# A change to a kernel

A Trainium2 kernel in Tile for eight cores. Each change is traced through the code before it is run; then its result is given, and at the end why.

## The inputs

From the reference program:

~~~python
kernel_name = 'mk_seq_postln_d2_jaxref_r4_5e042b'
~~~

The reference program's inputs, by name, type and shape, before any split over the cores:

~~~text
L0_attn_x: bfloat16 [8, 512, 256]
L0_attn_Wq: bfloat16 [256, 256]
L0_attn_bq: bfloat16 [256]
L0_attn_Wk: bfloat16 [256, 256]
L0_attn_bk: bfloat16 [256]
L0_attn_Wv: bfloat16 [256, 256]
L0_attn_bv: bfloat16 [256]
L0_attn_Wo: bfloat16 [256, 256]
L0_attn_bo: bfloat16 [256]
L0_attn_gamma: bfloat16 [256]
L0_attn_beta: bfloat16 [256]
L0_ffn_weight: bfloat16 [256, 256]
L1_attn_Wq: bfloat16 [256, 256]
L1_attn_Wkv: bfloat16 [128, 256]
L1_attn_Wproj: bfloat16 [256, 256]
L1_ffn_q_w: bfloat16 [1024, 256]
L1_ffn_k_w: bfloat16 [1024, 256]
L1_ffn_v_w: bfloat16 [64, 256, 128]
L1_ffn_o_w: bfloat16 [64, 128, 256]
L1_ffn_sel_v_w: bfloat16 [64, 256]
L1_ffn_sel_o_w: bfloat16 [64, 256]
L1_ffn_route_scale: bfloat16 [1]
~~~

## The kernel

This version passes the check below.

~~~python
import heapq
import math
from contextlib import ExitStack as _Stack
import ml_dtypes
import numpy as np
from concourse import mybir
BF = mybir.dt.bfloat16
F32 = mybir.dt.float32
ALU = mybir.AluOpType
ACT = mybir.ActivationFunctionType
AX = mybir.AxisListType
NT = 4
CORES = ("core_a", "core_b", "hbm")
def input_shard_spec():
    return {"L0_attn_x": (CORES, None, None)}
def _const_tables():
    ident = np.eye(128, dtype=np.float32)
    p = np.arange(128)
    even = ((p // 16) % 2 == 0).astype(np.float32)
    masks = np.stack([even, 1.0 - even], axis=1)
    theta = 1.0 / 10000.0 ** (np.arange(0, 16, 2, dtype=np.float32) / 16)
    fr = np.arange(512, dtype=np.float32)[:, None] * theta[None, :]
    cos = np.concatenate([np.cos(fr), np.cos(fr)], axis=1)
    sin = np.concatenate([-np.sin(fr), np.sin(fr)], axis=1)
    cs = np.concatenate([cos, sin], axis=1).reshape(NT, 128, 32).transpose(1, 0, 2).reshape(128, NT * 32)
    return np.concatenate([ident, masks, cs], axis=1).astype(ml_dtypes.bfloat16)
class _Plan:
    def __init__(self):
        self.free = {}
        self.begin(0.0)
    def begin(self, t):
        self.cur, self.end, self.last, self.top = t, {}, None, t
    def op(self, eng, dur):
        t = self.cur + (0.15 if self.last not in (None, eng) else 0.0)
        t = max(t, self.free.get(eng, 0.0)) + dur
        self.free[eng] = self.end[eng] = self.cur = t
        self.last = eng
        self.top = max(self.top, t)
class _Eng:
    def __init__(self, plan, eng, name):
        self._p, self._e, self._n = plan, eng, name
        self._rows = 128
    def _cost(self, m, a, k):
        aps = [v for v in list(a) + list(k.values()) if hasattr(v, "shape") and hasattr(v, "dtype")]
        out = k.get("out", a[0] if a else None)
        n = math.prod(out.shape[1:])
        if self._n == "T":
            rows = k["lhsT"].shape[0] if "lhsT" in k else 128
            extra = 0.108 if rows != self._rows else 0.0
            self._rows = rows
            return extra + max((0.83 if self._p.cur < 65 else 0.56) * n / 1000, 0.03)
        if self._n == "S":
            return (0.26 if hasattr(k.get("bias"), "shape") and hasattr(k.get("scale"), "shape") else 0.06) + 0.833 * n / 1000
        if self._n == "G":
            return 0.15 + 0.85 * n / 1000
        if m == "reciprocal":
            return 0.05 + 0.0066 * n
        if m in ("bn_stats", "tensor_reduce"):
            n = max(math.prod(v.shape[1:]) for v in aps)
        return 0.065 + (1.04 if any(v.dtype == F32 and math.prod(v.shape[1:]) > 8 for v in aps) else 0.52) * n / 1000
    def __getattr__(self, m):
        f = getattr(self._e, m)
        def call(*a, **k):
            self._p.op(self._n, self._cost(m, a, k))
            return f(*a, **k)
        return call
def kernel(tc, ins, outs):
    nc = tc.nc
    plan = _Plan()
    out = outs[0]
    ins = {k: v[tuple(slice(None) for _ in v.shape)] for k, v in ins.items()}
    V, S, G, T = (_Eng(plan, e, n) for e, n in ((nc.vector, "V"), (nc.scalar, "S"), (nc.gpsimd, "G"), (nc.tensor, "T")))
    Y, SQ, GQ = nc.sync, nc.scalar, nc.gpsimd
    consts_np = _const_tables()
    consts_d = nc.inline_tensor(consts_np, name="ktab")
    with (
        tc.sbuf_pool(name="persist", bufs=1) as pp,
        tc.sbuf_pool(name="work", bufs=2) as wp,
        tc.tile_pool(name="dscr", bufs=1, space=_dram()) as dp,
        _Stack() as stk2,
        _Stack() as ltk,
        _Stack() as stk,
        tc.tile_pool(name="psc", bufs=3, space=_psum()) as psc,
        tc.tile_pool(name="pmm", bufs=3, space=_psum()) as pmm,
        tc.tile_pool(name="poa", bufs=2, space=_psum()) as poa,
    ):
        e2 = stk2.enter_context(tc.tile_pool(name="mid", bufs=1))
        ep = stk.enter_context(tc.tile_pool(name="early", bufs=1))
        tok = {"mm": [0.0] * 3, "sc": [0.0] * 3, "p0": [0.0] * 5, "p0s": [0.0] * 4, "p1": [0.0] * 6, "acc": [0.0] * 2, "xg": [0.0] * 2, "wc0": [0.0] * 2, "wc1": [0.0] * 4}
        def take(r):
            t = min(tok[r]) if tok[r] else plan.cur
            if tok[r]:
                tok[r].remove(t)
            else:
                owed[r] = owed.get(r, 0) + 1
            plan.cur = max(plan.cur, t)
        owed = {}
        def give(r, n=1):
            for _ in range(n):
                if owed.get(r):
                    owed[r] -= 1
                else:
                    tok[r].append(plan.cur)
        def avail(r):
            while not tok[r] or min(tok[r]) > plan.cur + 0.3:
                yield max(0.25, min(tok[r]) - plan.cur) if tok[r] else 0.25
        def mm():
            take("mm")
            return pmm.tile([128, 512], F32, tag="mm", name="mm")
        def mmb():
            take("mm")
            return pmm.tile([128, 1024], BF, tag="mm", name="mmb")
        x_sb = ep.tile([128, NT, 256], BF, name="x_sb")
        Y.dma_start(out=x_sb[:], in_=ins["L0_attn_x"][0].rearrange("(n p) d -> p n d", p=128))
        consts = pp.tile([128, consts_np.shape[1]], BF, name="consts")
        SQ.dma_start(out=consts[:], in_=consts_d[:, :])
        ident = consts[:, 0:128]
        mask_e = consts[:, 128:129]
        mask_o = consts[:, 129:130]
        cs = consts[:, 130:].rearrange("p (n k) -> p n k", n=NT)
        def wload(name, eng, pool=None, tag=None):
            w = ins[name]
            kw = dict(tag=tag, bufs=2) if tag else {}
            t = (pool or ep).tile([128, w.shape[0] // 128, w.shape[1]], BF, name=name + "_sb", **kw)
            eng.dma_start(out=t[:], in_=w.rearrange("(k p) n -> p k n", p=128))
            return t
        wq0 = wload("L0_attn_Wq", Y)
        wk0 = wload("L0_attn_Wk", SQ)
        wv0 = wload("L0_attn_Wv", Y)
        with nc.allow_non_contiguous_dma(reason="small bias columns"):
            bq = ep.tile([128, 2, 1], BF, name="bq")
            Y.dma_start(out=bq[:], in_=ins["L0_attn_bq"].rearrange("(k p o) -> p k o", p=128, o=1))
            bk = ep.tile([128, 2, 1], BF, name="bk")
            Y.dma_start(out=bk[:], in_=ins["L0_attn_bk"].rearrange("(k p o) -> p k o", p=128, o=1))
        rows = ep.tile([128, 4, 256], BF, name="rows")
        G.memset(rows[:, 1, :], 0.0)
        GQ.dma_start(out=rows[0:1, 1, :], in_=ins["L0_attn_bo"].unsqueeze(0))
        bo_row = rows[:, 1, :]
        for j, nm in ((0, "L0_attn_bv"), (2, "L0_attn_gamma"), (3, "L0_attn_beta")):
            GQ.dma_start(out=rows[:, j, :], in_=ins[nm].unsqueeze(0).to_broadcast([128, 256]))
        bv_b, _, gam_b, bet_b = (rows[:, j, :] for j in range(4))
        rs_b = pp.tile([128, 1], BF, name="rs_b")
        GQ.dma_start(out=rs_b[:], in_=ins["L1_ffn_route_scale"].unsqueeze(0).to_broadcast([128, 1]))
        wo0 = wload("L0_attn_Wo", Y)
        wt_n = wload("L0_ffn_weight", SQ)
        wq1_n = wload("L1_attn_Wq", Y)
        wkv1_n = wload("L1_attn_Wkv", SQ)
        wp1_n = wload("L1_attn_Wproj", Y)
        sel_n = ep.tile([128, 256], BF, name="sel_n")
        Y.dma_start(out=sel_n[0:64, :], in_=ins["L1_ffn_sel_v_w"][:, :])
        Y.dma_start(out=sel_n[64:128, :], in_=ins["L1_ffn_sel_o_w"][:, :])
        qw_n = wload("L1_ffn_q_w", Y, wp, "xg")
        kw_n = wload("L1_ffn_k_w", Y, wp, "xg")
        vw = pp.tile([128, 64, 2, 128], BF, name="vw")
        vsrc = ins["L1_ffn_v_w"].rearrange("e (k p) n -> p e k n", p=128)
        for h in range(8):
            Y.dma_start(out=vw[:, 8 * h:8 * h + 8], in_=vsrc[:, 8 * h:8 * h + 8])
        SQ.preload_act_table_set("natural_log_exp_and_others")
        eps_t = pp.tile([128, 1], F32, name="eps_t")
        G.memset(eps_t[:], 1e-5)
        one_t = pp.tile([128, 1], F32, name="one_t")
        G.memset(one_t[:], 1.0)
        ones = pp.tile([128, 128], F32, name="ones")
        G.memset(ones[:], 1.0)
        ones_b = pp.tile([128, 128], BF, name="ones_b")
        G.memset(ones_b[:], 1.0)
        def tpose(dst_slices, src_slices, evac):
            n = len(src_slices)
            ps = mmb()
            for j, s in enumerate(src_slices):
                T.transpose(ps[:, 128 * j:128 * j + 128], s, ident)
            yield 0.0
            evac(dst_slices, ps[:, 0:128 * n])
            give("mm")
        def vcopy(o, i):
            V.tensor_copy(o, i)
        def scopy(o, i):
            S.copy(o, i)
        rden_all = pp.tile([128, NT, 40], F32, name="rden_all")
        xT = ep.tile([128, 2, 512], BF, name="xT")
        for c in range(2):
            for _ in tpose(xT[:, c, :], [x_sb[:, n, 128 * c:128 * c + 128] for n in range(NT)], vcopy):
                pass
        xb = ep.tile([128, NT, 256], F32, name="xb")
        q0T = ep.tile([128, 2, 512], BF, name="q0T")
        k0T = ep.tile([128, 2, 2, 512], BF, name="k0T")
        v0 = ep.tile([128, NT, 16, 17], BF, name="v0")
        G.memset(v0[:, :, :, 16:17], 1.0)
        for c in range(2):
            ps = mm()
            for k in range(2):
                T.matmul(ps[:], lhsT=wq0[:, k, 128 * c:128 * c + 128], rhs=xT[:, k, :], start=k == 0, stop=k == 1)
            S.activation(q0T[:, c, :], ps[:], ACT.Identity, bias=bq[:, c, :])
            give("mm")
            ps = mm()
            for k in range(2):
                T.matmul(ps[:], lhsT=wk0[:, k, 128 * c:128 * c + 128], rhs=xT[:, k, :], start=k == 0, stop=k == 1)
            V.tensor_scalar(out=k0T[:, c, 0, :], in0=ps[:], scalar1=bk[:, c, :], scalar2=mask_e, op0=ALU.add, op1=ALU.mult)
            V.tensor_scalar(out=k0T[:, c, 1, :], in0=ps[:], scalar1=bk[:, c, :], scalar2=mask_o, op0=ALU.add, op1=ALU.mult)
            give("mm")
        flags = set()
        def need(f):
            while f not in flags:
                yield 0.5
        def g_v0():
            for n in range(NT):
                yield from avail("mm")
                ps = mm()
                for k in range(2):
                    T.matmul(ps[:, 0:256], lhsT=xT[:, k, 128 * n:128 * n + 128], rhs=wv0[:, k, :], start=k == 0, stop=k == 1)
                yield 0.0
                V.tensor_tensor(out=v0[:, n, :, 0:16], in0=ps[:, 0:256].rearrange("p (h d) -> p h d", h=16),
                                in1=bv_b.rearrange("p (h d) -> p h d", h=16), op=ALU.add)
                give("mm")
                flags.add(("v0", n))
                yield 0.1
        def g_xb():
            for n in range(NT):
                G.tensor_tensor(out=xb[:, n], in0=x_sb[:, n], in1=bet_b, op=ALU.add)
                flags.add(("xb", n))
                yield 0.1
        ternT = e2.tile([128, 2, 256], BF, name="ternT")
        wqkv1T = e2.tile([128, 2, 384], BF, name="wqkv1T")
        wp1T = e2.tile([128, 2, 256], BF, name="wp1T")
        selT = e2.tile([128, 2, 128], BF, name="selT")
        qwT = e2.tile([128, 2, 1024], BF, name="qwT")
        kwT = e2.tile([128, 2, 1024], BF, name="kwT")
        tsc = pp.tile([128, 3], F32, name="tsc")
        def g_tern():
            wabs = ep.tile([128, 512], BF, tag="wabs", name="wabs")
            asum = ep.tile([128, 1], F32, name="asum")
            S.activation(wabs[:], wt_n[:].rearrange("p k n -> p (k n)"), ACT.Abs, accum_out=asum[:])
            yield 0.1
            yield from avail("mm")
            ps = mm()
            T.matmul(ps[:, 0:1], lhsT=ones[:], rhs=asum[:], start=True, stop=True)
            yield 0.0
            V.tensor_scalar(out=tsc[:, 0:1], in0=ps[:, 0:1], scalar1=1.0 / 65536.0, scalar2=1e-5, op0=ALU.mult, op1=ALU.max)
            give("mm")
            V.tensor_scalar(out=tsc[:, 1:2], in0=tsc[:, 0:1], scalar1=0.5, scalar2=None, op0=ALU.mult)
            V.tensor_scalar(out=tsc[:, 2:3], in0=tsc[:, 0:1], scalar1=-0.5, scalar2=None, op0=ALU.mult)
            yield 0.1
            tern = ep.tile([128, 2, 256], BF, name="tern")
            tneg = ep.tile([128, 2, 256], BF, tag="tneg", name="tneg")
            V.tensor_scalar(out=tneg[:], in0=wt_n[:], scalar1=tsc[:, 2:3], scalar2=None, op0=ALU.is_lt)
            V.tensor_scalar(out=tern[:], in0=wt_n[:], scalar1=tsc[:, 1:2], scalar2=None, op0=ALU.is_gt)
            V.tensor_tensor(out=tern[:], in0=tern[:], in1=tneg[:], op=ALU.subtract)
            yield 0.1
            for c in range(2):
                yield from avail("mm")
                yield from tpose(ternT[:, c, :], [tern[:, r, 128 * c:128 * c + 128] for r in range(2)], vcopy)
                yield 0.1
            flags.add("tern")
        def g_w1():
            for c in range(2):
                yield from avail("mm")
                yield from tpose(wqkv1T[:, c, :], [wq1_n[:, 0, 128 * c:128 * c + 128], wq1_n[:, 1, 128 * c:128 * c + 128],
                                        wkv1_n[:, 0, 128 * c:128 * c + 128]], vcopy)
                yield 0.1
            for c in range(2):
                yield from avail("mm")
                yield from tpose(wp1T[:, c, :], [wp1_n[:, r, 128 * c:128 * c + 128] for r in range(2)], vcopy)
                yield 0.1
            yield from avail("mm")
            yield from tpose(selT[:].rearrange("p c n -> p (c n)"), [sel_n[:, 0:128], sel_n[:, 128:256]], vcopy)
            flags.add("w1")
            yield 0.1
        def g_wqk():
            for dst, src in ((kwT, kw_n), (qwT, qw_n)):
                for c in range(2):
                    for r0 in (0, 4):
                        yield from avail("mm")
                        yield from tpose(dst[:, c, 128 * r0:128 * r0 + 512],
                              [src[:, r, 128 * c:128 * c + 128] for r in range(r0, r0 + 4)], vcopy)
                        yield 0.1
            flags.add("wqk")
        def ln_stats(src, sl):
            st = wp.tile([128, 6], F32, tag="st" + sl, bufs=2, name="st")
            V.bn_stats(st[:], src)
            mv = wp.tile([128, 2], F32, tag="mv" + sl, bufs=2, name="mv")
            V.bn_aggr(mv[:], st[:])
            rstd = wp.tile([128, 1], F32, tag="rstd" + sl, bufs=2, name="rstd")
            yield 0.0
            S.activation(rstd[:], mv[:, 1:2], ACT.Ln, bias=eps_t[:])
            S.activation(rstd[:], rstd[:], ACT.Exp, scale=-0.5)
            yield 0.0
            return mv, rstd
        def ln_apply(dst, src, mv, rstd):
            V.tensor_scalar(out=dst, in0=src, scalar1=mv[:, 0:1], scalar2=rstd[:], op0=ALU.subtract, op1=ALU.mult)
        def ln_apply_act(dst, src, mv, rstd, sl):
            nb = wp.tile([128, 1], F32, tag="nb" + sl, bufs=2, name="nb")
            V.tensor_scalar(out=nb[:], in0=mv[:, 0:1], scalar1=rstd[:], scalar2=-1.0, op0=ALU.mult, op1=ALU.mult)
            yield 0.0
            S.activation(dst, src, ACT.Identity, scale=rstd[:], bias=nb[:])
        def tr_tok(src, tag):
            t = wp.tile([128, 2, 128], BF, tag=tag, bufs=1, name=tag)
            yield from avail("mm")
            yield from tpose(t[:].rearrange("p c n -> p (c n)"), [src[:, 0:128], src[:, 128:256]], vcopy)
            return t
        k1T = e2.tile([128, NT, 128], BF, name="k1T")
        v1 = e2.tile([128, NT, 4, 17], BF, name="v1")
        G.memset(v1[:, :, :, 16:17], 1.0)
        qpad = [e2.tile([128, 4, 4, 32], BF, name=f"qpad{i}") for i in range(2)]
        kpad = [e2.tile([128, 4, 32], BF, name=f"kpad{i}") for i in range(2)]
        for i in range(2):
            G.memset(qpad[i][:], 0.0)
            G.memset(kpad[i][:], 0.0)
        x3 = pp.tile([128, NT, 256], F32, name="x3")
        x3T = pp.tile([128, 2, 512], BF, name="x3T")
        qfT = pp.tile([128, 8, 512], BF, name="qfT")
        kfT = pp.tile([128, 8, 512], BF, name="kfT")
        vf = pp.tile([128, NT, 8, 129], BF, name="vf")
        G.memset(vf[:, :, :, 128:129], 1.0)
        gT = pp.tile([128, 512], BF, name="gT")
        god = dp.tile([NT, 128, 128], BF, name="god")
        OFF = [0.0, 0.1, 0.2, 0.3]
        def g_exp0(i, p0, rg, sc, cnt):
            nk = i + 1
            S.activation(p0[:, rg, 0:nk, :], sc[:, 0:128 * nk].rearrange("p (j t) -> p j t", t=128), ACT.Exp, scale=0.25)
            give("sc")
            yield 0.0
            if rg == 3:
                G.affine_select(out=p0[:, :, i, :], in_=p0[:, :, i, :], pattern=[[0, 4], [1, 128]], compare_op=ALU.is_ge,
                                fill=0.0, base=0, channel_multiplier=-1)
                yield 0.0
                cnt[0] += 1
        def g_exp1(i, j, jj, p1, sc, cnt):
            S.activation(p1[:, jj].rearrange("p r t -> p (r t)"), sc[:], ACT.Exp, scale=0.25)
            give("sc")
            yield 0.0
            if j == i:
                pat, base, cm = [[0, 4], [1, 128]], 0, -1
            else:
                pat, base, cm = [[0, 4], [-1, 128]], -1, 1
            G.affine_select(out=p1[:, jj], in_=p1[:, jj], pattern=pat, compare_op=ALU.is_ge, fill=0.0, base=base,
                            channel_multiplier=cm)
            yield 0.0
            cnt[0] += 1
        slots = [0, 1, 2, 3]
        VOFF = 0.4
        def g_main(i):
            nk = i + 1
            p0s, cnt, off = {}, [0], OFF[i]
            if i:
                yield from need(("p0", i - 1))
            for c in range(2):
                for par in range(2):
                    pt = "p0" if i > 1 else "p0s"
                    yield from avail(pt)
                    take(pt)
                    p0 = ep.tile([128, 4, 4 if i > 1 else 2, 128], BF, tag=pt, bufs=5 if i > 1 else 4, name="p0")
                    p0s[c, par] = p0
                    for rg in range(4):
                        yield from avail("sc")
                        take("sc")
                        sc = psc.tile([128, 512], F32, tag="sc", name="sc")
                        for j in range(nk):
                            T.matmul(sc[:, 128 * j:128 * j + 128],
                                     lhsT=k0T[32 * rg:32 * rg + 32, c, par, 128 * j:128 * j + 128],
                                     rhs=q0T[32 * rg:32 * rg + 32, c, 128 * i:128 * i + 128],
                                     start=True, stop=True)
                        push(plan.cur, off, g_exp0(i, p0, rg, sc, cnt))
                        yield 0.0
            flags.add(("p0", i))
            yield 0.1
            yield from need(("v0", i))
            while cnt[0] < 4 or not slots:
                yield 0.2
            slot = slots.pop(0)
            sl = str(slot)
            yield from avail("mm")
            av = mm()
            for c in range(2):
                for par in range(2):
                    for rg in range(4):
                        h = c * 8 + rg * 2 + par
                        for j in range(nk):
                            T.matmul(av[:, 17 * h:17 * h + 17], lhsT=p0s[c, par][:, rg, j, :], rhs=v0[:, j, h, :],
                                     start=j == 0, stop=j == nk - 1)
            give(pt, 4)
            yield 0.1
            avv = av[:, 0:272].rearrange("p (h d) -> p h d", d=17)
            rd = rden_all[:, i, 0:16]
            V.reciprocal(rd.unsqueeze(2), avv[:, :, 16:17])
            o = wp.tile([128, 16, 16], BF, tag="oo" + sl, bufs=1, name="o0")
            V.tensor_tensor(out=o[:], in0=avv[:, :, 0:16], in1=rd.unsqueeze(2).to_broadcast([128, 16, 16]), op=ALU.mult)
            give("mm")
            yield 0.1
            yield from avail("mm")
            oT = yield from tr_tok(o[:].rearrange("p h d -> p (h d)"), "tT" + sl)
            yield 0.1
            yield from avail("mm")
            ps = mm()
            for k in range(2):
                T.matmul(ps[:, 0:256], lhsT=oT[:, k, :], rhs=wo0[:, k, :], start=k == 0, stop=False)
            T.matmul(ps[:, 0:256], lhsT=ones_b[:], rhs=bo_row, start=False, stop=True)
            yield 0.1
            mv, rstd = yield from ln_stats(ps[:, 0:256], sl)
            y = wp.tile([128, 256], F32, tag="bf" + sl, bufs=1, name="y0")
            V.scalar_tensor_tensor(out=y[:], in0=ps[:, 0:256], scalar=mv[:, 0:1], in1=gam_b, op0=ALU.subtract, op1=ALU.mult)
            give("mm")
            yield 0.1
            yield from need(("xb", i))
            pre = wp.tile([128, 256], F32, tag="pre" + sl, bufs=1, name="pre")
            V.scalar_tensor_tensor(out=pre[:], in0=y[:], scalar=rstd[:], in1=xb[:, i, :], op0=ALU.mult, op1=ALU.add)
            left_early()
            mv, rstd = yield from ln_stats(pre[:], sl)
            yield 0.1
            x1 = wp.tile([128, 256], BF, tag="xx" + sl, bufs=1, name="x1")
            ln_apply(x1[:], pre[:], mv, rstd)
            x1r = wp.tile([128, 256], F32, tag="xr" + sl, bufs=1, name="x1r")
            yield from ln_apply_act(x1r[:], pre[:], mv, rstd, sl)
            yield 0.1
            yield from avail("mm")
            x1T = yield from tr_tok(x1[:], "tT" + sl)
            yield from need("tern")
            yield 0.1
            yield from avail("mm")
            ps = mm()
            for k in range(2):
                T.matmul(ps[:, 0:256], lhsT=x1T[:, k, :], rhs=ternT[:, k, :], start=k == 0, stop=k == 1)
            yield 0.1
            pre = wp.tile([128, 256], F32, tag="pre" + sl, bufs=1, name="pre")
            V.scalar_tensor_tensor(out=pre[:], in0=ps[:, 0:256], scalar=tsc[:, 0:1], in1=x1r[:], op0=ALU.mult, op1=ALU.add)
            give("mm")
            mv, rstd = yield from ln_stats(pre[:], sl)
            yield 0.1
            x2 = wp.tile([128, 256], BF, tag="xx" + sl, bufs=1, name="x2")
            ln_apply(x2[:], pre[:], mv, rstd)
            x2r = wp.tile([128, 256], F32, tag="xr" + sl, bufs=1, name="x2r")
            yield from ln_apply_act(x2r[:], pre[:], mv, rstd, sl)
            yield 0.1
            yield from avail("mm")
            x2T = yield from tr_tok(x2[:], "tT" + sl)
            yield from need("w1")
            yield 0.1
            yield from avail("mm")
            ps = mm()
            for k in range(2):
                T.matmul(ps[:, 0:384], lhsT=x2T[:, k, :], rhs=wqkv1T[:, k, :], start=k == 0, stop=k == 1)
            yield 0.1
            qk = ps[:, 0:320].rearrange("p (h d) -> p h d", d=16)
            sq = wp.tile([128, 20, 16], F32, tag="bf" + sl, bufs=1, name="sq")
            S.activation(sq[:], qk, ACT.Square)
            S.copy(v1[:, i, :, 0:16], ps[:, 320:384].rearrange("p (h d) -> p h d", d=16))
            ss = wp.tile([128, 20], F32, tag="ss" + sl, bufs=1, name="ss")
            yield 0.0
            V.tensor_reduce(out=ss[:], in_=sq[:], axis=AX.X, op=ALU.add)
            V.tensor_scalar(out=ss[:], in0=ss[:], scalar1=2.0 ** -60, scalar2=None, op0=ALU.max)
            yield 0.1
            S.activation(ss[:], ss[:], ACT.Ln)
            S.activation(ss[:], ss[:], ACT.Exp, scale=0.5)
            yield 0.0
            V.tensor_scalar(out=ss[:], in0=ss[:], scalar1=1e-6, scalar2=None, op0=ALU.add)
            V.reciprocal(ss[:], ss[:])
            yield 0.1
            qn = wp.tile([128, 20, 16], BF, tag="ba" + sl, bufs=1, name="qn")
            V.tensor_tensor(out=qn[:], in0=qk, in1=ss[:].unsqueeze(2).to_broadcast([128, 20, 16]), op=ALU.mult)
            give("mm")
            ra = wp.tile([128, 20, 16], BF, tag="bb" + sl, bufs=1, name="ra")
            rb = wp.tile([128, 20, 16], BF, tag="bc" + sl, bufs=1, name="rb")
            V.tensor_tensor(out=ra[:], in0=qn[:], in1=cs[:, i, 0:16].unsqueeze(1).to_broadcast([128, 20, 16]), op=ALU.mult)
            V.tensor_tensor(out=rb[:, :, 0:8], in0=qn[:, :, 8:16], in1=cs[:, i, 16:24].unsqueeze(1).to_broadcast([128, 20, 8]), op=ALU.mult)
            V.tensor_tensor(out=rb[:, :, 8:16], in0=qn[:, :, 0:8], in1=cs[:, i, 24:32].unsqueeze(1).to_broadcast([128, 20, 8]), op=ALU.mult)
            yield 0.1
            qp, kp = qpad[i % 2], kpad[i % 2]
            V.tensor_tensor(out=qp[:, :, :, 0:16].rearrange("p r g d -> p g r d"),
                            in0=ra[:, 0:16, :].rearrange("p (g r) d -> p g r d", g=4),
                            in1=rb[:, 0:16, :].rearrange("p (g r) d -> p g r d", g=4), op=ALU.add)
            V.tensor_tensor(out=kp[:, :, 0:16], in0=ra[:, 16:20, :], in1=rb[:, 16:20, :], op=ALU.add)
            yield 0.1
            qT = wp.tile([128, 4, 128], BF, tag="bq" + sl, bufs=1, name="q1T")
            yield from avail("mm")
            pst = mmb()
            for r in range(4):
                T.transpose(pst[:, 128 * r:128 * r + 128], qp[:, r].rearrange("p g d -> p (g d)"), ident)
            T.transpose(pst[:, 512:640], kp[:].rearrange("p g d -> p (g d)"), ident)
            yield 0.1
            V.tensor_copy(qT[:].rearrange("p r t -> p (r t)"), pst[:, 0:512])
            yield 0.0
            S.copy(k1T[:, i, :], pst[:, 512:640])
            give("mm")
            yield 0.1
            js = [i] if i == 0 else [i - 1, i]
            nj = len(js)
            p1s, cnt = [], [0]
            flags.add(("k1", i))
            if i:
                yield from need(("p1", i - 1))
            for g in range(4):
                yield from avail("p1")
                take("p1")
                p1 = e2.tile([128, 2, 4, 128], BF, tag="p1", bufs=6, name="p1")
                p1s.append(p1)
                for jj, j in enumerate(js):
                    yield from avail("sc")
                    take("sc")
                    sc = psc.tile([128, 512], F32, tag="sc", name="sc")
                    T.matmul(sc[:], lhsT=k1T[32 * g:32 * g + 32, j, :],
                             rhs=qT[32 * g:32 * g + 32, :, :], start=True, stop=True)
                    push(plan.cur, off, g_exp1(i, j, jj, p1, sc, cnt))
                    yield 0.0
            flags.add(("p1", i))
            while cnt[0] < 4 * nj:
                yield 0.2
            yield from avail("mm")
            av = mm()
            for g in range(4):
                for r in range(4):
                    h = g * 4 + r
                    for jj, j in enumerate(js):
                        T.matmul(av[:, 17 * h:17 * h + 17], lhsT=p1s[g][:, jj, r, :], rhs=v1[:, j, g, :],
                                 start=jj == 0, stop=jj == nj - 1)
            give("p1", 4)
            yield 0.1
            avv = av[:, 0:272].rearrange("p (h d) -> p h d", d=17)
            rd = rden_all[:, i, 16:32]
            V.reciprocal(rd.unsqueeze(2), avv[:, :, 16:17])
            o = wp.tile([128, 16, 16], BF, tag="oo" + sl, bufs=1, name="o1")
            V.tensor_tensor(out=o[:], in0=avv[:, :, 0:16], in1=rd.unsqueeze(2).to_broadcast([128, 16, 16]), op=ALU.mult)
            give("mm")
            yield 0.1
            yield from avail("mm")
            oT = yield from tr_tok(o[:].rearrange("p h d -> p (h d)"), "tT" + sl)
            yield 0.1
            yield from avail("mm")
            ps = mm()
            for k in range(2):
                T.matmul(ps[:, 0:256], lhsT=oT[:, k, :], rhs=wp1T[:, k, :], start=k == 0, stop=k == 1)
            yield 0.1
            pre = wp.tile([128, 256], F32, tag="pre" + sl, bufs=1, name="pre")
            V.tensor_tensor(out=pre[:], in0=ps[:, 0:256], in1=x2r[:], op=ALU.add)
            give("mm")
            mv, rstd = yield from ln_stats(pre[:], sl)
            yield 0.1
            x3b = wp.tile([128, 256], BF, tag="xx" + sl, bufs=1, name="x3b")
            ln_apply(x3b[:], pre[:], mv, rstd)
            yield from ln_apply_act(x3[:, i, :], pre[:], mv, rstd, sl)
            yield 0.1
            ts = slice(128 * i, 128 * i + 128)
            yield from avail("mm")
            yield from tpose(x3T[:, :, ts], [x3b[:, 0:128], x3b[:, 128:256]],
                  lambda o_, i_: V.tensor_copy(o_, i_.rearrange("p (c n) -> p c n", c=2)))
            x3l = wp.tile([128, 256], BF, tag="oo" + sl, bufs=1, name="x3l")
            V.tensor_tensor(out=x3l[:], in0=x3[:, i, :], in1=x3b[:], op=ALU.subtract)
            yield 0.1
            yield from avail("mm")
            x3lT = yield from tr_tok(x3l[:], "tT" + sl)
            yield 0.1
            yield from avail("mm")
            ps = mm()
            for k in range(2):
                T.matmul(ps[:, 0:128], lhsT=x3T[:, k, ts], rhs=selT[:, k, :], start=k == 0, stop=False)
            for k in range(2):
                T.matmul(ps[:, 0:128], lhsT=x3lT[:, k, :], rhs=selT[:, k, :], start=False, stop=k == 1)
            yield 0.1
            lg = wp.tile([128, 16, 8], F32, tag="ba" + sl, bufs=1, name="lg")
            V.tensor_copy(lg[:].rearrange("p g e -> p (g e)"), ps[:, 0:128])
            pe = wp.tile([128, 16, 8], F32, tag="bb" + sl, bufs=1, name="pe")
            yield 0.0
            S.activation(pe[:].rearrange("p g e -> p (g e)"), ps[:, 0:128], ACT.Exp, scale=-1.0)
            S.activation(pe[:], pe[:], ACT.Ln, bias=one_t[:])
            S.activation(pe[:], pe[:], ACT.Exp, scale=-1.0)
            give("mm")
            m1 = wp.tile([128, 16], F32, tag="m1" + sl, bufs=1, name="m1")
            yield 0.0
            V.tensor_reduce(out=m1[:], in_=lg[:], axis=AX.X, op=ALU.max)
            eq = wp.tile([128, 16, 8], F32, tag="bf" + sl, bufs=1, name="eq")
            V.tensor_tensor(out=eq[:], in0=lg[:], in1=m1[:].unsqueeze(2).to_broadcast([128, 16, 8]), op=ALU.is_ge)
            l2 = wp.tile([128, 16, 8], F32, tag="bc" + sl, bufs=1, name="l2")
            V.scalar_tensor_tensor(out=l2[:], in0=eq[:], scalar=-3e38, in1=lg[:], op0=ALU.mult, op1=ALU.add)
            m2 = wp.tile([128, 16], F32, tag="m2" + sl, bufs=1, name="m2")
            V.tensor_reduce(out=m2[:], in_=l2[:], axis=AX.X, op=ALU.max)
            V.tensor_tensor(out=eq[:], in0=lg[:], in1=m2[:].unsqueeze(2).to_broadcast([128, 16, 8]), op=ALU.is_ge)
            yield 0.1
            V.tensor_tensor(out=eq[:], in0=eq[:], in1=pe[:], op=ALU.mult)
            sm = wp.tile([128, 16], F32, tag="sm" + sl, bufs=1, name="sm")
            V.tensor_reduce(out=sm[:], in_=eq[:], axis=AX.X, op=ALU.add)
            V.tensor_scalar(out=sm[:], in0=sm[:], scalar1=1e-9, scalar2=None, op0=ALU.max)
            V.reciprocal(sm[:], sm[:])
            V.tensor_scalar(out=sm[:], in0=sm[:], scalar1=rs_b[:], scalar2=None, op0=ALU.mult)
            gt = wp.tile([128, 16, 8], BF, tag="bq" + sl, bufs=1, name="gt")
            V.tensor_tensor(out=gt[:], in0=eq[:], in1=sm[:].unsqueeze(2).to_broadcast([128, 16, 8]), op=ALU.mult)
            yield 0.1
            yield from avail("mm")
            pst = mmb()
            T.transpose(pst[:, 0:128], gt[:].rearrange("p g e -> p (g e)"), ident)
            yield 0.0
            V.tensor_copy(gT[:, ts], pst[:, 0:128])
            give("mm")
            slots.append(slot)
            Y.dma_start(out=god[i], in_=gT[:, ts])
            yield 0.1
            vq.append((plan.cur + 5.0, i))
            if not vbusy:
                vbusy.append(1)
                push(plan.cur + 5.0, VOFF, g_v())
            yield from need("wqk")
            for wT, dst in ((kwT, kfT), (qwT, qfT)):
                for h0 in (0, 4):
                    yield from avail("mm")
                    ps = mm()
                    for h in range(4):
                        for k in range(2):
                            T.matmul(ps[:, 128 * h:128 * h + 128], lhsT=wT[:, k, 128 * (h0 + h):128 * (h0 + h) + 128],
                                     rhs=x3T[:, k, ts], start=k == 0, stop=k == 1)
                    yield 0.0
                    S.copy(dst[:, h0:h0 + 4, ts], ps[:].rearrange("p (h t) -> p h t", h=4))
                    give("mm")
                    yield "T"
            mains.append(i)
            if len(mains) == NT:
                push(plan.cur, 0.0, g_att("a"))
                push(plan.cur + 0.5, 0.0, g_att("b"))
        mains = []
        vq, vbusy, vdone, parked = [], [], [], []
        def g_vmm(i, h, ps, xg):
            h4 = h % 4
            for e in range(8):
                for k in range(2):
                    T.matmul(ps[:, 128 * h4:128 * h4 + 128], lhsT=xg[:, k, e, :], rhs=vw[:, 8 * h + e, k, :],
                             start=e == 0 and k == 0, stop=e == 7 and k == 1)
            give("xg")
            if h4 < 3:
                return
            yield 0.0
            hh = h // 4
            S.copy(vf[:, i, hh * 4:hh * 4 + 4, 0:128], ps[:].rearrange("p (h d) -> p h d", h=4))
            give("acc")
            vdone.append(i)
            if len(vdone) == 2 * NT:
                for off, g in parked:
                    push(plan.cur, off, g)
            yield 0.0
        def g_v():
            while vq:
                t, i = vq.pop(0)
                if t > plan.cur:
                    yield t - plan.cur
                ts = slice(128 * i, 128 * i + 128)
                for hh in range(2):
                    yield from avail("acc")
                    take("acc")
                    ps = poa.tile([128, 512], F32, tag="acc", name="vacc")
                    for h4 in range(4):
                        h = hh * 4 + h4
                        if h % 2 == 0:
                            gb = wp.tile([128, 2, 8, 128], BF, tag="gb", bufs=2, name="gb")
                            Y.dma_start(out=gb[:].rearrange("p h e t -> p (h e t)"),
                                        in_=god[i, 8 * h:8 * h + 16, :].rearrange("e t -> (e t)").unsqueeze(0).to_broadcast([128, 2048]))
                        yield from avail("xg")
                        take("xg")
                        xg = wp.tile([128, 2, 8, 128], BF, tag="xg", bufs=2, name="xg")
                        for k in range(2):
                            V.tensor_tensor(out=xg[:, k], in0=x3T[:, k, ts].unsqueeze(1).to_broadcast([128, 8, 128]),
                                            in1=gb[:, h % 2], op=ALU.mult)
                            if k == 0:
                                yield 0.0
                        push(plan.cur + 0.1, 0.4, g_vmm(i, h, ps, xg))
                        yield 0.0
            vbusy.clear()
        heap = []
        seq = iter(range(10**9))
        early = [9]
        def push(t, off, g):
            heapq.heappush(heap, (t + off, next(seq), t, off, g))
        def run():
            while heap:
                _, _, t, off, g = heapq.heappop(heap)
                plan.begin(t)
                assert t < 5000.0, "emission order is stuck"
                try:
                    r = next(g)
                except StopIteration:
                    continue
                if r == "park":
                    if len(vdone) < 2 * NT:
                        parked.append((off, g))
                    else:
                        push(plan.cur, off, g)
                elif isinstance(r, str):
                    push(plan.end.get(r, plan.cur), off, g)
                else:
                    push(plan.top + max(r, 0.2), off, g)
        late = {}
        def left_early():
            early[0] -= 1
            if early[0]:
                return
            stk.close()
            late["lp"] = lp = ltk.enter_context(tc.tile_pool(name="late", bufs=1, reuse_waits="tile"))
            late["ow"] = ow = lp.tile([128, 64, 256], BF, name="ow")
            osrc = ins["L1_ffn_o_w"].rearrange("e p d -> p e d")
            def g_ow():
                for h in range(8):
                    Y.dma_start(out=ow[:, 8 * h:8 * h + 8], in_=osrc[:, 8 * h:8 * h + 8])
                    yield 4.0
            push(plan.cur, 0.0, g_ow())
        def early_chain(g):
            yield from g
            left_early()
        heads = [(qh, h) for qh in range(2) for h in range(8)]
        mine = pp.tile([128, NT, 256], BF, name="mine")
        oacc, wctx = {}, {}
        oq, obusy = [], []
        def g_att(w):
            lp = late["lp"]
            while heads:
                qh, h = heads.pop(0)
                qs = slice(256 * qh, 256 * qh + 256)
                gb = lp.tile([128, 2, 8, 128], BF, tag="gbo" + w, name="gbo")
                Y.dma_start(out=gb[:].rearrange("p n e t -> p n (e t)"),
                            in_=god[2 * qh:2 * qh + 2, 64 + 8 * h:72 + 8 * h, :].rearrange("n e t -> n (e t)").unsqueeze(0).to_broadcast([128, 2, 1024]))
                pf = lp.tile([128, NT, 256], BF, tag="pf" + w, name="pf")
                for j2 in range(2):
                    yield from avail("sc")
                    take("sc")
                    sc = psc.tile([128, 2, 256], F32, tag="sc", name="sc")
                    for j in range(2):
                        T.matmul(sc[:, j, :], lhsT=kfT[:, h, 128 * (2 * j2 + j):128 * (2 * j2 + j) + 128],
                                 rhs=qfT[:, h, qs], start=True, stop=True)
                    yield 0.0
                    S.activation(pf[:, 2 * j2:2 * j2 + 2, :], sc[:], ACT.Exp, scale=1.0 / math.sqrt(128.0))
                    give("sc")
                    yield "T" if j2 == 0 else 0.1
                yield "park"
                yield from avail("mm")
                av = mm()
                for q in range(2):
                    for j in range(NT):
                        T.matmul(av[:, 129 * q:129 * q + 129], lhsT=pf[:, j, 128 * q:128 * q + 128], rhs=vf[:, j, h, :],
                                 start=j == 0, stop=j == NT - 1)
                yield 0.1
                avv = av[:, 0:258].rearrange("p (q d) -> p q d", q=2)
                rd = rden_all[:, 2 * qh:2 * qh + 2, 32 + h:33 + h]
                V.reciprocal(rd, avv[:, :, 128:129])
                ctx = wp.tile([128, 2, 128], BF, tag="ctx" + w, bufs=1, name="ctx")
                V.tensor_tensor(out=ctx[:], in0=avv[:, :, 0:128], in1=rd.to_broadcast([128, 2, 128]), op=ALU.mult)
                give("mm")
                yield 0.1
                yield from avail("mm")
                pst = mmb()
                for q in range(2):
                    T.transpose(pst[:, 128 * q:128 * q + 128], ctx[:, q, :], ident)
                yield 0.1
                ctxT = wp.tile([128, 256], BF, tag="ctxT" + w, bufs=1, name="ctxT")
                S.copy(ctxT[:], pst[:, 0:256])
                give("mm")
                yield 0.1
                for q in range(2):
                    yield from avail(f"wc{q}")
                    take(f"wc{q}")
                    wc = lp.tile([128, 8, 128], BF, tag=f"wc{q}", bufs=(2, 4)[q], name="wc")
                    cq = slice(128 * q, 128 * q + 128)
                    V.tensor_tensor(out=wc[:], in0=ctxT[:, cq].unsqueeze(1).to_broadcast([128, 8, 128]), in1=gb[:, q], op=ALU.mult)
                    wctx[2 * qh + q, h] = wc
                    lag = 0 if q == 0 or qh == 0 else 2
                    if h >= lag:
                        oq.append((2 * qh + q, h - lag))
                    if h == 7:
                        oq.extend((2 * qh + q, hh) for hh in range(8 - lag, 8))
                    if not obusy:
                        obusy.append(1)
                        push(plan.cur + 0.1, 0.3, g_o())
                yield 0.1
        def g_o():
            ow = late["ow"]
            while oq:
                i, h = oq.pop(0)
                if i not in oacc:
                    yield from avail("acc")
                    take("acc")
                    oacc[i] = poa.tile([128, 512], F32, tag="acc", name="oacc")
                ps = oacc[i][:, 0:256]
                for e in range(8):
                    T.matmul(ps, lhsT=wctx[i, h][:, e, :], rhs=ow[:, 8 * h + e, :],
                             start=h == 0 and e == 0, stop=h == 7 and e == 7)
                give(f"wc{i % 2}")
                if h == 7:
                    push(plan.cur + 0.1, -1.0, g_out(i))
                yield 0.0
            obusy.clear()
        def g_out(i):
            pre = wp.tile([128, 256], F32, tag="pre0", bufs=1, name="pre")
            V.tensor_tensor(out=pre[:], in0=oacc[i][:, 0:256], in1=x3[:, i, :], op=ALU.add)
            give("acc")
            mv, rstd = yield from ln_stats(pre[:], "0")
            ln_apply(mine[:, i, :], pre[:], mv, rstd)
            yield 0.1
            ev = wp.tile([128, 8, 256], BF, tag="gb", bufs=2, name="ev")
            with tc.collective(replica_groups=[list(range(8))], shared_outs=[ev[:]], sems=1) as cc:
                (recv,) = cc.sems
                cc.remote_dma_broadcast_einops(ev[:], mine[:, i, :], remote_sem=recv, repeat="R p f -> S p R f")
                cc.wait_inc(recv, 16, acquire=[ev[:]])
            Y.dma_start(out=out[:, 128 * i:128 * i + 128, :].rearrange("r p d -> p r d"), in_=ev[:])
        plan.free.clear()
        for t, off, g in ((5.0, 0.0, early_chain(g_v0())), (7.0, 0.0, g_main(0)), (8.5, 0.3, early_chain(g_xb())), (8.0, 0.1, g_main(1)), (9.0, 0.1, early_chain(g_tern())),
                          (9.0, 0.2, g_main(2)), (12.0, 0.2, early_chain(g_w1())), (10.0, 0.3, g_main(3)), (20.0, 0.2, early_chain(g_wqk()))):
            push(t, off, g)
        run()
def _psum():
    from concourse import bass
    return bass.MemoryType.PSUM
def _dram():
    from concourse import bass
    return bass.MemoryType.DRAM
~~~

## The check

Each version is built for the chip and then run in the instruction-level simulator with its race detector on. The run must end, and the outputs must be finite and agree with the reference within bounds. A version can fail by a data race, a semaphore race, a deadlock, NaN or inf, wrong values, a read of memory that it has not written, or a refusal by the build. The simulator fills memory that was never written with NaN and refuses most reads of bytes that still belong to an earlier tile. Tile gives a tile its slot at its first write; tiles of one tag take their slots in the order in which the code first writes them, while other ready work may be reordered; a deadlock over slots is found when the kernel is built. The race detector takes semaphore waits and drains, with what follows from them, as order. Queue order serves between TensorE's matmuls and transposes, except in the row-tile case below; on another engine it does not order a compute instruction's write after an earlier compute instruction's read, whatever the distance. It also counts as data races, when nothing orders them, two engines on one PSUM bank and 32-partition quadrant, reads included; two matmuls from different row tiles of one tiling mode into one bank and quadrant; and two Pool instructions in which different Q7 cores both read or both write the same 16 partitions, the cores being counted from each operand's start partition. A wait on an engine's compute instruction covers its earlier compute instructions. Most reads of SBUF or PSUM bytes last written under another tensor's name are refused, padding included.

## Change 1, to the kernel above

~~~diff
--- before.py
+++ after.py
@@ -101,9 +101,9 @@
                     owed[r] -= 1
                 else:
                     tok[r].append(plan.cur)
-        def avail(r):
-            while not tok[r] or min(tok[r]) > plan.cur + 0.3:
-                yield max(0.25, min(tok[r]) - plan.cur) if tok[r] else 0.25
+        def avail(r, n=1):
+            while len(tok[r]) < n or sorted(tok[r])[n - 1] > plan.cur + 0.3:
+                yield max(0.25, sorted(tok[r])[n - 1] - plan.cur) if len(tok[r]) >= n else 0.25
         def mm():
             take("mm")
             return pmm.tile([128, 512], F32, tag="mm", name="mm")
@@ -314,12 +314,13 @@
         gT = pp.tile([128, 512], BF, name="gT")
         god = dp.tile([NT, 128, 128], BF, name="god")
         OFF = [0.0, 0.1, 0.2, 0.3]
-        def g_exp0(i, p0, rg, sc, cnt):
+        def g_exp0(i, p0, rg, R, sc, cnt):
             nk = i + 1
-            S.activation(p0[:, rg, 0:nk, :], sc[:, 0:128 * nk].rearrange("p (j t) -> p j t", t=128), ACT.Exp, scale=0.25)
+            S.activation(p0[:, rg:rg + R, 0:nk, :], sc[:, 0:128 * nk * R].rearrange("p (r j t) -> p r j t", j=nk, t=128),
+                         ACT.Exp, scale=0.25)
             give("sc")
             yield 0.0
-            if rg == 3:
+            if rg + R == 4:
                 G.affine_select(out=p0[:, :, i, :], in_=p0[:, :, i, :], pattern=[[0, 4], [1, 128]], compare_op=ALU.is_ge,
                                 fill=0.0, base=0, channel_multiplier=-1)
                 yield 0.0
@@ -350,16 +351,19 @@
                     take(pt)
                     p0 = ep.tile([128, 4, 4 if i > 1 else 2, 128], BF, tag=pt, bufs=5 if i > 1 else 4, name="p0")
                     p0s[c, par] = p0
-                    for rg in range(4):
-                        yield from avail("sc")
-                        take("sc")
-                        sc = psc.tile([128, 512], F32, tag="sc", name="sc")
-                        for j in range(nk):
-                            T.matmul(sc[:, 128 * j:128 * j + 128],
-                                     lhsT=k0T[32 * rg:32 * rg + 32, c, par, 128 * j:128 * j + 128],
-                                     rhs=q0T[32 * rg:32 * rg + 32, c, 128 * i:128 * i + 128],
-                                     start=True, stop=True)
-                        push(plan.cur, off, g_exp0(i, p0, rg, sc, cnt))
+                    R = (4, 2, 1, 1)[i]
+                    for r0 in range(0, 4, max(R, 2)):
+                        banks = range(r0, r0 + max(R, 2), R)
+                        yield from avail("sc", len(banks))
+                        for rb in banks:
+                            take("sc")
+                            sc = psc.tile([128, 512], F32, tag="sc", name="sc")
+                            for rg in range(rb, rb + R):
+                                for j in range(nk):
+                                    cj = 128 * ((rg - rb) * nk + j)
+                                    T.matmul(sc[:, cj:cj + 128], lhsT=k0T[32 * rg:32 * rg + 32, c, par, 128 * j:128 * j + 128],
+                                             rhs=q0T[32 * rg:32 * rg + 32, c, 128 * i:128 * i + 128], start=True, stop=True)
+                            push(plan.cur, off, g_exp0(i, p0, rb, R, sc, cnt))
                         yield 0.0
             flags.add(("p0", i))
             yield 0.1
@@ -492,14 +496,14 @@
                 take("p1")
                 p1 = e2.tile([128, 2, 4, 128], BF, tag="p1", bufs=6, name="p1")
                 p1s.append(p1)
+                yield from avail("sc", nj)
                 for jj, j in enumerate(js):
-                    yield from avail("sc")
                     take("sc")
                     sc = psc.tile([128, 512], F32, tag="sc", name="sc")
                     T.matmul(sc[:], lhsT=k1T[32 * g:32 * g + 32, j, :],
                              rhs=qT[32 * g:32 * g + 32, :, :], start=True, stop=True)
                     push(plan.cur, off, g_exp1(i, j, jj, p1, sc, cnt))
-                    yield 0.0
+                yield 0.0
             flags.add(("p1", i))
             while cnt[0] < 4 * nj:
                 yield 0.2
~~~

### Trace

1. The hunks, in order.
- `avail(r, n=1)`: host-side pacing only. It now asks for n tokens of class `r` within 0.3 of `plan.cur`.
- `g_exp0`: takes `R`, reads `128 * nk * R` columns of `sc`, writes `p0[:, rg:rg + R, 0:nk, :]`, and selects when `rg + R == 4`. It touches PSUM tag "sc" (3 slots) and SBUF tags "p0s"/"p0".
- `g_main`, first attention: `R = (4, 2, 1, 1)[i]` row groups share one `sc` tile, with column offset `cj`. It touches the "sc" banks, `k0T` and `q0T`.
- `g_main`, second attention: one `avail("sc", nj)` ahead of the `js` loop, and one `yield 0.0` after it. It touches the same "sc" tag.

2. Can `avail` with n above 1 stall emission? "sc" starts with three tokens, `[0.0] * 3`. The calls ask for `len(banks)` or `nj`, at most 2. When `len(tok[r]) >= n` fails it yields 0.25. When the second token lies in the future it yields `sorted(tok[r])[n - 1] - plan.cur`. Holders of tokens are the `g_exp0`, `g_exp1` and `g_att` generators. The first two give theirs back on their first step, and `g_att` does so after its exponential, with no request for "sc" between its `take` and its `give`. So every held token returns, and two come free in time. No yield lies between `avail` and the two `take("sc")` calls. Default calls with n=1 compute the old condition. Emission advances.

3. The loop ranges by hand.
- i=0: R=4, `range(0, 4, 4)` gives r0=0, and `banks = range(0, 4, 4)` = {0}. One tile, rg 0..3, nk=1.
- i=1: R=2, r0 in {0, 2}, one bank each: {0}, then {2}. rg 0,1 go to the first tile and 2,3 to the second.
- i=2 and i=3: R=1, r0 in {0, 2}, banks {0, 1} then {2, 3}. Each tile holds one rg.

All four rg are covered for every i.

4. Do columns stay inside a bank? `cj = 128 * ((rg - rb) * nk + j)`. For i=0, cj = 0, 128, 256, 384, ending at 512. For i=1, rg-rb=1 and j=1 gives 384, ending at 512. For i=2, j=2 gives 256, ending at 384. For i=3, j=3 gives 384, ending at 512. The tile is `[128, 512]` F32, 2048 bytes, exactly one bank. No overrun.

5. Does the evacuation read the layout that was written? `"p (r j t) -> p r j t", j=nk, t=128` places block (r, j) at 128*(r*nk + j), which equals `cj`. Its shape for i=0 is [128, 4, 1, 128], matching `p0[:, 0:4, 0:1, :]`. For i=1 it is [128, 2, 2, 128] against `p0[:, 0:2, 0:2, :]`, where p0 has second extent 2. For i=3 it is [128, 1, 4, 128] against an extent of 4. ScalarE may read PSUM and write bf16 SBUF. Three free dims fit a four-dim pattern. Legal and consistent.

6. Does the select fire once per (c, par)? `rg + R == 4` holds for rb=0 at R=4, rb=2 at R=2, and rb=3 at R=1. That makes four increments of `cnt[0]` per i, and `while cnt[0] < 4` ends. The select's generator was pushed after the other exponentials of the same p0, with an equal or later time and a higher sequence number, and it takes one extra step. The mask therefore follows the writes it needs in program order. Tile tracks those accesses between ScalarE and Pool.

7. Does `start=True` on several matmuls in one bank lose data? Each (rg, j) block is a single matmul with `start=True, stop=True`. The bank-wide clear affects bits, not data, and no later matmul adds to these columns. Values as such would survive.

8. Who writes one bank together? At i=0, c=0, par=0 the issue order on TensorE is:
- rg=0: `lhsT=k0T[0:32, ...]`, `rhs=q0T[0:32, ...]`, into sc columns 0-127.
- rg=1: operands from partitions 32:64, into columns 128-255 of the same sc.
- rg=2: partitions 64:96, into columns 256-383.
- rg=3: partitions 96:128, into columns 384-511.

Operand start partitions 0, 32, 64 and 96 select row tiles (0,0), (32,0), (64,0) and (96,0). K is 32 and M is 128 in all four, so they are one tiling mode. M is 128, so each output covers partitions 0-127, all four quadrants of the bank. The question is whether anything orders rg=0's write before rg=1's.

9. Looking for that order. Between the two `T.matmul` calls there is no evacuation, no `take` and no yield; `push(plan.cur, off, g_exp0(...))` comes only after the whole rg loop. Both write one tile, so the slot is not reassigned between them. Two TensorE instructions on one tile get no semaphore wait from Tile, only queue order. Matmuls of different row tiles run concurrently in the array. The Trainium skill's PSUM page says different row tiles cannot access the same bank at the same time, that software must synchronise them, and that such writes into one bank and quadrant raised the collision error at four or more fp32 columns per matmul. Here each writes 128 columns. Disjoint columns do not help, because the conflict is by bank and quadrant. In the earlier text each rg had its own `sc` tile, hence its own bank, and a reuse of that bank came after the exponential that emptied it. The new packing removes that separation.

10. The same at i=1: rg 0 and 1 share a tile, as do rg 2 and 3. The j=0 and j=1 matmuls of one rg are one row tile and are ordered by the queue. The pair rg=0, j=1 then rg=1, j=0 crosses row tiles with no wait. At i=2 and i=3, R=1 leaves one rg per bank, so these are clean.

11. The second attention: for one g, both j use `k1T[32 * g:32 * g + 32, j, :]`, the same row tile, into two separate `sc` tiles. Successive g values use fresh tiles, each behind its slot's release. Moving `avail` outside the loop alters pacing only, and nj=2 is at most 3 slots. Nothing new there.

12. Build limits: no pool, tag, buffer count or tile shape changes, and "sc" stays at 3 banks. Slot order within "sc" stays take-then-write, with the reader pushed after each tile. No cycle or refusal shows.

13. Weighing: the build should go through, and the arithmetic and indices agree. The fault is the four row tiles of i=0 writing one bank and quadrant set with nothing but queue order between them, on every schedule, in the first attention block emitted. The i=1 pairs repeat it. The forecast is a data race on a PSUM bank, reported at the packed `sc` tile.

Verdict before the run: it fails with a data race (chance of passing: 3 in 100).

### Result

The version failed with a data race.

~~~text
concourse.bass_interp.WorkerRaceCondition: Worker process crashed during simulation: 1 (exit code 1), 2 (exit code 1), 3 (exit code 1), 4 (exit code 1), 5 (exit code 1), 6 (exit code 1), 7 (exit code 1), 8 (exit code 1)
Worker 1 raised bass_rust.PsumBankConflict: PSUM bank conflict (core 0): PE WRITE(sc_239) and the earlier PE WRITE(sc_239) both use PSUM bank 0, partitions 0-31, and nothing orders them: the earlier instruction is PE instruction #34 and engine PE is only synchronized with PE instructions through #24. PSUM collision: two Tensor Engine matmuls from different row tiles (stationary operands at SBUF partitions 0 and 32, tiling mode 32x128) write the same PSUM bank quadrant (partitions 0-127 and 0-127) without ordering. The PE array runs different row tiles of one tiling mode concurrently; on trn2 t [cut]
Prior Instruction I-240 :  PE Matmult out=[dt.float32@sc_239_set:[[512, 128], [1, 128]]] in=[dt.bfloat16@q0T_189_set:[[1024, 32], [1, 128]], dt.bfloat16@k0T_190_set:[[2048, 32], [1, 128]]] start_tensor_calc=True stop_tensor_calc=True tile_size=(32, 128) tile_position=(0, 0) ldweights=False  layer=timed_kernel
Current Instruction I-241 :  PE Matmult out=[dt.float32@sc_239_set+128:[[512, 128], [1, 128]]] in=[dt.bfloat16@q0T_189_set+32768:[[1024, 32], [1, 128]], dt.bfloat16@k0T_190_set+65536:[[2048, 32], [1, 128]]] start_tensor_calc=True stop_tensor_calc=True tile_size=(32, 128) tile_position=(32, 0) ldweights=False  layer=timed_kernel
Prior Instruction Traceback:
File "kernel.py", line 804, in kernel
run()
File "kernel.py", line 677, in run
r = next(g)
File "kernel.py", line 364, in g_main
T.matmul(sc[:, cj:cj + 128], lhsT=k0T[32 * rg:32 * rg + 32, c, par, 128 * j:128 * j + 128],
File "kernel.py", line 65,
~~~

## Trying a fix

Steps 8 and 9 found it: I-240 at tile_position (0, 0) and I-241 at (32, 0) both write sc_239, the latter at +128, unordered: earlier PE #34, synchronized through #24. `R = (4, 2, 1, 1)[i]` packs them; each row group needs its own bank, at i=1 too.

~~~diff
--- before.py
+++ after.py
@@ -352,5 +352,5 @@
                     p0 = ep.tile([128, 4, 4 if i > 1 else 2, 128], BF, tag=pt, bufs=5 if i > 1 else 4, name="p0")
                     p0s[c, par] = p0
-                    R = (4, 2, 1, 1)[i]
+                    R = 1
                     for r0 in range(0, 4, max(R, 2)):
                         banks = range(r0, r0 + max(R, 2), R)
~~~

Every sc tile now holds one row group, so no unevacuated bank is written from two row tiles, and reuse waits for the exponential. Paired issue and the moved `avail` stay. Two of three sc slots are taken at once, only when two tokens are back, so no slot cycle appears. `rg + R == 4` still fires once per p0, giving four counts. The remaining risk is the shifted emission order, or a later fault that the first one hid. Chance of passing: 88 in 100.

The patched version passed the check.

The pass confirms that with one row group per `sc` tile the race is gone; the patched version was not run on a chip. The patch cures the fault and gives up the packing at i=0 and 1, with its fewer, wider exponentials; the paired banks stay. "each row group needs its own bank" is too strong: a bank may pass to another row group once its exponential has emptied it. No hunk was tested alone.

## Why change 1 failed

The deciding rule is in the message and on the Trainium skill's PSUM page: different row tiles of one tiling mode may not write one bank and quadrant unordered. Before the change each row group had its own `sc` tile, and a slot came back only behind the exponential that read it. A chip would be harmed: the page measured error 1004 at four or more fp32 columns per matmul, and here each writes 128.

The trace in hindsight. The forecast was right, and by the real cause. Steps 8 and 9 decided it.

Recounted: `cj` plus its 128 columns ends at 512 for i=0, 1 and 3 and at 384 for i=2; three "sc" tokens against requests of at most 2; four increments of `cnt[0]` per i.

The i=1 pairs of step 10 rest on the same rule but were not reached, since the simulation stopped at the first conflict. The patched version has neither case. The failing run settles that the build went through, and with it that emission ended, as steps 2 and 6 claim. The passing run bears out the values only for `R = 1`; the block order of step 5 and the mask's effect in step 6, for R of 4 and 2, were tested by no printed run.

To carry over. When a change packs several small-K matmuls into one PSUM tile, check the start partitions of their operands: blocks at different 32-row starts are different row tiles and, where they are of one tiling mode, need a wait between writes to one bank and quadrant, even in disjoint columns.
